# Multi-head attention with normalised queries and keys, gated by a feed-forward network

A Trainium2 kernel in raw Bass, and a series of changes to it. Each change is traced through the code, then its result is given.

The kernel handles eight units of 512 rows. The first two are prepared before the loop, and each body then runs attention for one unit, while all but the last two prepare another, over 32 steps and 64 score groups. The tensor engine writes scores into three PSUM slots, the scalar engine applies `Exp` into a ring of eight `probs` buffers, and the tensor engine weighs V from that ring into `heads_o`. The `misc` bank serves transposes, QKV, the feed-forward products and the projection in turn, passed between the tensor and vector engines by the counts `main.filled` and `main.free`. Q and K are split into three bf16 parts, stored to DRAM and reloaded into rings, with every cross-engine order carried by semaphores.

## The inputs

The reference program's inputs, by name, type and shape:

~~~text
L0_attn_x: float32 [4, 1024, 128]
L0_attn_Wqkv: float32 [384, 128]
L0_attn_bqkv: float32 [384]
L0_attn_Wproj: float32 [128, 128]
L0_attn_bproj: float32 [128]
L0_attn_qn_w: float32 [8]
L0_attn_kn_w: float32 [8]
L0_ffn_w_gate: int32 [384, 128]
L0_ffn_w_up: int32 [384, 128]
L0_ffn_w_down: int32 [128, 384]
~~~

## The kernel

This version passes the check below. Parts that the changes do not touch are left out, as marked.

~~~python
from contextlib import ExitStack
import concourse.bass as bass
from concourse import mybir
F32 = mybir.dt.float32
BF16 = mybir.dt.bfloat16
I32 = mybir.dt.int32
U32 = mybir.dt.uint32
ALU = mybir.AluOpType
ACT = mybir.ActivationFunctionType
AX_X = mybir.AxisListType.X
AX_XY = mybir.AxisListType.XY
P = 128
D = 128
H = 16
HD = D // H
HIDDEN = 384
HC = HIDDEN // P
B, S = 4, 1024
UNIT = 512
T = UNIT // P
UNITS = B * S // UNIT
QUADS = H // 4
KT = S // P
STEPS = QUADS * KT
GROUPS = 2 * STEPS
PARTS = 3
ROWS = PARTS * PARTS * HD
KROWS = ROWS + PARTS
SRING = 3
PRING = 8
VW = 32
BLOCKS = UNIT // VW
LN_EPS = 1e-5
RMS_EPS = 1e-6
W_SCALE = 1.0 / 127.0
SCORE_SCALE = HD ** -0.5
SAFE_BOUND = 60.0
RSQRT_MAGIC = 1597463007.0
POST_JOBS = [(2, "proj", 0)]
PREP_JOBS = [(7, "qkv", 0), (8, "qkv", 1), (9, "qkv", 2), (10, "qkv", 3)]
FFN_JOBS = [(4, "gate", 0), (5, "gate", 1), (6, "gate", 2), (12, "up", 0), (14, "up", 1), (16, "up", 2),
            (26, "down", 0)]
DOWN_STEPS = {20: 0, 22: 1, 24: 2, 26: 3}
X_T_STEP, K_T_STEP, K_SPLIT_STEP, Q_T_STEP, Q_SPLIT_STEP = 1, 17, 19, 21, 25
GENERAL_JOBS = [(0, "xT", 0)] + [(1 + t, "qkv", t) for t in range(T)] + [(5, "kT", 1), (6, "qT", 0)]
FIRST_JOBS = [(0, "xT", 0)] + [(1 + t, "qkv", t) for t in range(T)] + [(5, "qT", 0), (6, "kT", 1), (7, "down", 0), (8, "down", 1)]
SECOND_JOBS = GENERAL_JOBS
TANH_GATE_GROUP = 16
TANH_Y_GROUP = 60
LATE_TANH_GROUP = 8
LATE_G2_STEP = 6
X_STATS_STEPS = (26, 28, 29)
RMS_STEPS = {11: (0, 1), 12: (2,), 13: (3, 4)}
class Jobs:
    def __init__(self, jobs, before):
        self.order = [(name, arg) for _, name, arg in sorted(jobs)]
        self.steps = [step for step, _, _ in sorted(jobs)]
        self.before = before
    def free(self, name, arg=0):
        return self.before + self.order.index((name, arg))
    def filled(self, name, arg=0):
        return self.before + self.order.index((name, arg)) + 1
    def at(self, step):
        return [job for job, s in zip(self.order, self.steps) if s == step]
def jobs_of(post, prep, before):
    return Jobs(POST_JOBS * post + (PREP_JOBS + FFN_JOBS) * prep, before)
N_GENERAL, N_POST, N_FIRST = len(GENERAL_JOBS), len(POST_JOBS), len(FIRST_JOBS)
N_NEXT = len(PREP_JOBS) + len(FFN_JOBS)
LAST_JOBS = Jobs(POST_JOBS, N_FIRST + (UNITS - 2) * N_NEXT + (UNITS - 1) * N_POST)
def slot_of(g):
    return 1 if g == GROUPS - 1 else g % SRING
def last_user(g):
    slot = slot_of(g)
    return next(k for k in range(g - 1, g - 6, -1) if slot_of(k % GROUPS) == slot)
def attention_ffn(nc, x, WqkvT, bqkv, WprojT, bproj, qn_w, kn_w, w_gateT, w_upT, w_downT, out, force_general=False):
    with ExitStack() as ctx:
        def sb(name, shape, dt=F32):
            return ctx.enter_context(nc.sbuf_tensor(name, shape, dt))
        def sem(name):
            return ctx.enter_context(nc.semaphore(name))
        q_rows = nc.dram_tensor("q_rows", (UNITS, H, HD, PARTS, UNIT), BF16, kind="Internal").ap()
        k_rows = nc.dram_tensor("k_rows", (B, PARTS, HD, H, S), BF16, kind="Internal").ap()
        shifts = nc.dram_tensor("shifts", (UNITS, PARTS, H, UNIT), BF16, kind="Internal").ap()
        scores = ctx.enter_context(nc.psum_tensor("scores", [P, SRING, 2, 512], F32))
        heads_o = ctx.enter_context(nc.psum_tensor("heads_o", [P, UNIT], F32))
        misc = ctx.enter_context(nc.psum_tensor("misc", [P, 512], F32))
# ... lines 87 to 128 left out
        class Workspace:
            def __init__(self, tag, room, bank, n, parts=None):
                self.bank = bank
                self.xn = room(tag + "xn", [P, T, D])
                self.xT = room(tag + "xT", [P, UNIT])
                self.qk = room(tag + "qk", [P, T, 2 * D])
                self.sq = room(tag + "sq", [P, T, 2 * D])
                self.qkn = self.sq
                self.full = room(tag + "full", [P, UNIT])
                self.rest = room(tag + "rest", [P, UNIT])
                self.parts = room(tag + "parts", [P, 2, PARTS, UNIT], BF16) if parts is None else parts
                self.rs_t, self.rs_y = rs_t[:, n, :], rs_y[:, n, :]
# ... lines 141 to 155 left out
        class Sems:
            def __init__(self, tag, early=0):
                self.early = early
                self.filled = sem(tag + "filled")
                self.free = sem(tag + "free")
                self.xn_ready = sem(tag + "xn_ready")
                self.sq_ready = sem(tag + "sq_ready")
                self.rms_ready = sem(tag + "rms_ready")
                self.qkn_ready = sem(tag + "qkn_ready")
                self.k_split = sem(tag + "k_split")
                self.q_split = sem(tag + "q_split")
                self.k_stored = sem(tag + "k_stored")
                self.q_stored = sem(tag + "q_stored")
        def tile(name, shape, dt=F32):
            return sb(name, shape, dt)[:]
        misc_ap = misc[:]
        first_ws = Workspace("a_", tile, misc_ap, 0)
        second_ws = Workspace("b_", early_room, scores[:, 0, 0, :], 1, second_parts)
        assert early_at[0] <= PRING * 2 * UNIT
        banks = scores[:].rearrange("p a b c -> p (a b) c")
        gate_banks = banks[:, 1:1 + HC, :]
# ... lines 177 to 216 left out
        K_STORED = PARTS * 16
        Q_STORED = 16
        W_DMAS = 4
        FFN_DMAS = 5
        HEAD_DMAS = 2 * PARTS
        KQ_DMAS = 2 * PARTS + 1
        ENGINES = 5
        x_v = x.rearrange("b (t p) c -> p (b t) c", p=P)
        out_v = out.rearrange("b (u t p) c -> (b u) p t c", p=P, t=T)
        def need(engine, semaphore, value):
            if not isinstance(value, int) or value > 0:
                engine.wait_ge(semaphore, value)
        block = ctx.enter_context(nc.Block())
        def run_bodies(engine, body):
            before = N_FIRST
            body(0, jobs_of(0, 1, before), post=False, prep=True, first=True)
            before += N_NEXT
            step = N_NEXT + N_POST
            with engine.Fori(0, UNITS - 3) as k:
                body(k + 1, jobs_of(1, 1, k * step + before), post=True, prep=True, first=False)
            before += (UNITS - 3) * step
            with engine.Fori(0, 2) as k:
                body(k + UNITS - 2, jobs_of(1, 0, k * N_POST + before), post=True, prep=False, first=False)
        first_jobs, second_jobs = Jobs(FIRST_JOBS, 0), Jobs(SECOND_JOBS, 0)
        def general_path(engine, run):
            engine.wait_ge(bound_ready, 1)
            flag = engine.value_load(unsafe[0:1, 0:1], min_val=0, max_val=1)
            with engine.If(flag > 0):
                run()
                engine.wait_ge(g_over, ENGINES)
        @block.sync
        def _(sp):
            for u in range(UNITS):
                sp.dma_start(x_all[:, u * T:(u + 1) * T, :], x_v[:, u * T:(u + 1) * T, :]).then_inc(
                    x_first if u < 2 else x_rest, 16)
            sp.sem_inc(out_stored, 16)
            sp.wait_ge(zeros_set, 1)
            sp.dma_start(shifts.rearrange("u a h s -> (u a h s)").rearrange("(p f) -> p f", p=P),
                         zeros.bitcast(BF16)).then_inc(shifts_zero, 16)
            def store_k(u, p, ws, s):
                sp.wait_ge(s.k_split, p + 1)
                for c in range(PARTS):
                    dst = k_rows[bass.ds(u // 2, 1), c, :, :, bass.ds(u % 2 * UNIT, UNIT)]
                    sp.dma_start(dst.rearrange("b d h s -> h d (b s)"), ws.parts[:, 1, c, :]).then_inc(s.k_stored, 16)
            def store_q(u, p, ws, s):
                sp.wait_ge(s.q_split, p + 1)
                sp.dma_start(q_rows[bass.ds(u, 1)].rearrange("u h d r s -> (u h d) r s"), ws.parts[:, 0, :, :]
                             ).then_inc(s.q_stored, 16)
            def load_q(i, heads, slot, n, done):
                src = q_rows[bass.ds(i, 1), heads, :, :, :].rearrange("u h d r s -> (u d r) h s")
                for c in range(PARTS):
                    sp.dma_start(q_ring[c * PARTS * HD:(c + 1) * PARTS * HD, slot, 0:n, :], src).then_inc(done, 16)
            def load_k(i, heads, slot, n, done):
                src = k_rows[bass.ds(i // 2, 1), :, :, heads, :].rearrange("b c d h s -> (b c d) h s")
                for r in range(PARTS):
                    sp.dma_start(k_ring[r:ROWS:PARTS, slot, 0:n, :], src).then_inc(done, 16)
            def load_shifts(i, q, done):
                sp.dma_start(q_ring[ROWS:KROWS, q, :, :], shifts[bass.ds(i, 1), :, 4 * q:4 * q + 4, :].rearrange(
                    "u a h s -> (u a) h s")).then_inc(done, 16)
            def load_quads(i, quads, first=False):
                for q in quads:
                    if not first:
                        sp.wait_ge(probs_used, (i - 1) * STEPS + KT * (q + 1))
                    heads = slice(4 * q, 4 * q + 4)
                    load_k(i, heads, q, 4, kq_loaded[q])
                    load_q(i, heads, q, 4, kq_loaded[q])
                    load_shifts(i, q, kq_loaded[q])
            def store_out(i):
                sp.wait_ge(out_ready, i + 1)
                sp.dma_start(out_v[bass.ds(i, 1)].rearrange("a p t c -> p (a t) c"), joined_x[:]).then_inc(out_stored, 16)
            sp.wait_ge(shifts_zero, 16)
            def run_general():
# ... lines 289 to 291 left out
                with sp.Fori(0, UNITS) as u:
                    store_k(u, u, first_ws, general)
                    store_q(u, u, first_ws, general)
                sp.wait_ge(general.k_stored, (UNITS + 1) * K_STORED)
                sp.wait_ge(general.q_stored, (UNITS + 1) * Q_STORED)
                with sp.Fori(0, UNITS) as u:
                    with sp.Fori(0, H) as h:
                        n = u * H + h
                        load_k(u, bass.ds(h, 1), 0, 1, g_loaded)
                        load_q(u, bass.ds(h, 1), 0, 1, g_loaded)
                        sp.wait_ge(g_shift, n + 2)
                        dst = shifts[bass.ds(u, 1), :, bass.ds(h, 1), :].rearrange("u a h (t p) -> p (u a h) t", p=P)
                        for a in range(PARTS):
                            sp.dma_start(dst[:, a, :], shift_parts[:, a, :], allow_slow_non_contiguous=True
                                         ).then_inc(g_stored, 16)
                sp.wait_ge(g_stored, (UNITS * H + 1) * PARTS * 16)
                sp.drain().then_inc(g_over, 1)
            general_path(sp, run_general)
            store_q(0, 0, first_ws, main)
            store_k(1, 0, second_ws, second)
            store_k(0, 0, first_ws, main)
            sp.wait_ge(ones_set, 1)
            sp.wait_ge(main.q_stored, Q_STORED)
            load_q(0, slice(0, 4), 0, 4, kq_loaded[0])
            load_shifts(0, 0, kq_loaded[0])
            sp.wait_ge(second.k_stored, K_STORED)
            sp.wait_ge(main.k_stored, K_STORED)
            load_k(0, slice(0, 4), 0, 4, kq_loaded[0])
            load_quads(0, range(1, QUADS), first=True)
            store_q(1, 0, second_ws, second)
            def body(i, jobs, post, prep, first):
                if not first:
                    sp.wait_ge(main.k_stored, (i + 1) * K_STORED if prep else (UNITS - 1) * K_STORED)
                    sp.wait_ge(main.q_stored, i * Q_STORED)
                    load_quads(i, range(QUADS))
                if post:
                    store_out(i - 1)
                if prep:
                    store_k(i + 2, i + 1, first_ws, main)
                    store_q(i + 2, i + 1, first_ws, main)
                if first:
                    sp.wait_ge(second.q_stored, Q_STORED)
            run_bodies(sp, body)
            store_out(UNITS - 1)
            sp.wait_ge(out_stored, (UNITS + 1) * 16)
            sp.wait_ge(main.k_stored, (UNITS - 1) * K_STORED)
            sp.wait_ge(main.q_stored, (UNITS - 1) * Q_STORED)
        @block.gpsimd
        def _(pool):
            nc.gpsimd.memset(ident[:], 0.0).then_inc(ident_zero, 1)
            pool.wait_ge(ident_zero, 1)
            nc.gpsimd.affine_select(out=ident[:], in_=ident[:], compare_op=ALU.not_equal, fill=1.0, base=0,
                                    pattern=[[-1, P]], channel_multiplier=1).then_inc(ident_ready, 1)
            pool.wait_ge(ident_ready, 1)
            nc.gpsimd.memset(k_ring[64:KROWS, :, :, :].bitcast(U32), 0x3F803F80).then_inc(ring_set, 1)
            pool.wait_ge(ring_set, 1)
            nc.gpsimd.memset(v_ring[:], 0.0).then_inc(ring_set, 1)
            pool.wait_ge(ring_set, 2)
            nc.gpsimd.memset(v_ring[:, :, :, :, HD:HD + 1], 1.0).then_inc(ones_set, 1)
            pool.wait_ge(ffn_loaded, FFN_DMAS * 16)
            nc.gpsimd.tensor_scalar(w_ffn[:], w_int, W_SCALE, None, ALU.mult).then_inc(w_ready, 1)
            def square(jobs, ws, s):
                pool.wait_ge(s.free, jobs.filled("qkv", T - 1) + s.early)
                nc.gpsimd.tensor_tensor(ws.sq, ws.qk, ws.qk, ALU.mult).then_inc(s.sq_ready, 1)
            def norm(m, p, ws, s):
                pool.wait_ge(s.rms_ready, p + 1)
                some = slice(m * D, (m + 1) * D)
                heads = ws.qk[:, :, some].rearrange("p t (h d) -> p t h d", d=HD)
                r = ws.rs_y.rearrange("p (t h) -> p t h", t=T)[:, :, m * H:(m + 1) * H]
                nc.gpsimd.tensor_tensor(ws.qkn[:, :, some].rearrange("p t (h d) -> p t h d", d=HD), heads,
                                        r.unsqueeze(3).broadcast_to(heads.shape), ALU.mult).then_inc(s.qkn_ready, 1)
            def other_parts(n, m, ws, done):
                pool.wait_ge(part_ready, n + 1)
                nc.gpsimd.tensor_tensor(ws.rest, ws.full, ws.parts[:, m, 0, :], ALU.subtract)
                pool.drain()
                nc.gpsimd.tensor_copy(ws.parts[:, m, 1, :], ws.rest)
                pool.drain()
                nc.gpsimd.tensor_tensor(ws.parts[:, m, 2, :], ws.rest, ws.parts[:, m, 1, :], ALU.subtract
                                        ).then_inc(done, 1)
            def load_v(i, first):
                for q in range(QUADS):
                    if not first:
                        pool.wait_ge(probs_used, (i - 1) * STEPS + KT * (q + 1))
                        pool.sem_inc(v_turns, 1)
                    for t in range(KT):
                        src = v_all[:, bass.ds(i // 2 * KT + t, 1), 4 * q * HD:4 * (q + 1) * HD]
                        move = nc.gpsimd.tensor_copy(v_ring[:, q, t, :, 0:HD],
                                                     src.rearrange("p t (h d) -> p (t h) d", d=HD))
                    move.then_inc(v_loaded[q], 1)
            def run_general():
                with pool.Fori(0, UNITS) as u:
                    square(Jobs(GENERAL_JOBS, u * N_GENERAL), first_ws, general)
                    norm(1, u, first_ws, general)
                    norm(0, u, first_ws, general)
                pool.drain().then_inc(g_over, 1)
            general_path(pool, run_general)
            pool.wait_ge(ones_set, 1)
            pool.wait_ge(main.free, first_jobs.filled("qkv", T - 1))
            pool.wait_ge(second.free, second_jobs.filled("qkv", T - 1))
            load_v(0, first=True)
            norm(0, 0, first_ws, main)
# ... lines 393 to 397 left out
            def body(i, jobs, post, prep, first):
                if not first:
                    load_v(i, first)
                if prep:
                    square(jobs, first_ws, main)
                    norm(1, i + 1, first_ws, main)
                    norm(0, i + 1, first_ws, main)
            run_bodies(pool, body)
        @block.tensor
        def _(pe):
            def transposed(bank, tiles):
                for t, tile in enumerate(tiles):
                    last = nc.tensor.transpose(bank[:, t * P:(t + 1) * P], tile, ident[:])
                return last
            def prep_job(name, arg, p, jobs, ws, s):
                halves = [job for job, _ in jobs.order if job in ("kT", "qT")]
                need(pe, s.free, jobs.free(name, arg) + s.early)
                if name == "xT":
                    pe.wait_ge(s.xn_ready, p + 1)
                    last = transposed(ws.bank, [ws.xn[:, t, :] for t in range(T)])
                elif name == "qkv":
                    last = nc.tensor.matmul(ws.bank[:, 0:3 * D], ws.xT[:, arg * P:(arg + 1) * P], wqkv[:],
                                            start=True, stop=True)
                else:
                    pe.wait_ge(s.qkn_ready, 2 * p + 1 + halves.index(name))
                    last = transposed(ws.bank, [ws.qkn[:, t, arg * D:(arg + 1) * D] for t in range(T)])
                last.then_inc(s.filled, 1)
            def ffn_job(name, arg, i, jobs):
                need(pe, main.free, jobs.free(name, arg))
                if (name, arg) == ("gate", 0):
                    pe.wait_ge(xT_ready, i + 1)
                w = w_ffn[:, 0 if name == "gate" else 1, arg * P:(arg + 1) * P]
                nc.tensor.matmul(misc_ap, w, first_ws.xT, start=True, stop=True).then_inc(main.filled, 1)
            def down(tiles, jobs, arg=0):
                if tiles[0] == 0:
                    pe.wait_ge(main.free, jobs.free("down", arg))
                for t in tiles:
                    for c in range(HC):
                        last = nc.tensor.matmul(misc[:, t * D:(t + 1) * D], gate[:, c, t * P:(t + 1) * P],
                                                w_ffn[:, 2, c * D:(c + 1) * D], start=c == 0, stop=c == HC - 1)
                if tiles[-1] == T - 1:
                    last.then_inc(main.filled, 1)
            def project(i, jobs):
                need(pe, main.free, jobs.free("proj"))
                pe.wait_ge(attn_ready, i)
                for t in range(T):
                    last = nc.tensor.matmul(misc[:, t * D:(t + 1) * D], attnT[:, t * P:(t + 1) * P], wproj[:],
                                            start=True, stop=True)
                last.then_inc(main.filled, 1)
            pe.wait_ge(ident_ready, 1)
            pe.wait_ge(w_loaded, W_DMAS * 16)
            def run_general():
                with pe.Fori(0, UNITS) as u:
# ... lines 451 to 453 left out
                with pe.Fori(0, UNITS * H) as n:
                    pe.wait_ge(g_loaded, (n + 1) * (HEAD_DMAS * 16))
                    for t in range(T):
                        if t < 2:
                            pe.wait_ge(g_shift, n + 1)
                        else:
                            pe.wait_ge(g_max, n * T + t - 1)
                        for half in range(2):
                            last = nc.tensor.matmul(scores[:, t % 2, half, :], q_ring[0:ROWS, 0, 0, t * P:(t + 1) * P],
                                                    k_ring[0:ROWS, 0, 0, half * 512:(half + 1) * 512],
                                                    start=True, stop=True)
                        last.then_inc(g_scores, 1)
                pe.drain().then_inc(g_over, 1)
            general_path(pe, run_general)
            def first_job(name, arg):
                prep_job(name, arg, 0, first_jobs, first_ws, main)
            def second_job(name, arg):
                prep_job(name, arg, 0, second_jobs, second_ws, second)
            def early_hidden(unit, which, banks):
                for c in range(HC):
                    last = nc.tensor.matmul(banks[c], w_ffn[:, which, c * P:(c + 1) * P],
                                            (first_ws, second_ws)[unit].xT, start=True, stop=True)
                last.then_inc(ffn_filled, 1)
            gates = [gate_banks[:, c, :] for c in range(HC)]
            first_job("xT", 0)
            second_job("xT", 0)
            for t in range(T):
                first_job("qkv", t)
                second_job("qkv", t)
            pe.wait_ge(w_ready, 1)
            early_hidden(0, 0, gates)
            early_hidden(0, 1, up_banks)
            first_job("qT", 0)
            second_job("kT", 1)
            first_job("kT", 1)
            pe.wait_ge(ffn_free, 1)
            early_hidden(1, 0, gates)
            second_job("qT", 0)
            pe.wait_ge(ffn_free, 2)
            down(range(T), first_jobs)
            early_hidden(1, 1, up_banks)
            pe.wait_ge(ffn_free, 4)
            down([0, 1], first_jobs, 1)
            def score_group(g, i, first):
                q, t, pair = g // (2 * KT), g // 2 % KT, g % 2
                if first and g == 0:
                    pe.wait_ge(second.free, N_GENERAL)
                if g % (2 * KT) == 0:
                    pe.wait_ge(kq_loaded[q], (i + 1) * (KQ_DMAS * 16))
                if not first or last_user(g) >= 0:
                    pe.wait_ge(probs_ready, i * GROUPS + last_user(g) + 1)
                for k in range(2):
                    j = 2 * pair + k
                    last = nc.tensor.matmul(scores[:, slot_of(g), k, :], k_ring[:, q, j, t * P:(t + 1) * P],
                                            q_ring[:, q, j, :], start=True, stop=True)
                last.then_inc(scores_ready, 1)
            def weigh_v(n, i):
                q, t = n // KT, n % KT
                if t == 0:
                    pe.wait_ge(v_loaded[q], i + 1)
                    need(pe, o_free, i * QUADS + q)
                pe.wait_ge(probs_ready, i * GROUPS + 2 * n + 2)
                for j in range(4):
                    last = nc.tensor.matmul(heads_o[j * VW:(j + 1) * VW, :], v_ring[:, q, t, j, :],
                                            probs[:, (2 * n + j // 2) % PRING, j % 2, :],
                                            start=t == 0, stop=t == KT - 1)
                last.then_inc(probs_used, 1)
            def body(i, jobs, post, prep, first):
                score_group(0, i, first)
                for n in range(STEPS):
                    score_group(2 * n + 1, i, first)
                    if not prep and n < STEPS - 1:
                        score_group(2 * n + 2, i, first)
                    if n > 0:
                        weigh_v(n - 1, i)
                    elif post:
                        weigh_v(STEPS - 1, i - 1)
                    if prep and n < STEPS - 1:
                        score_group(2 * n + 2, i, first)
                    for name, arg in jobs.at(n):
                        if (n, name, arg) in PREP_JOBS:
                            prep_job(name, arg, i + 1, jobs, first_ws, main)
                        elif name == "proj":
                            project(i, jobs)
                        elif name != "down":
                            ffn_job(name, arg, i, jobs)
                    if prep and n in DOWN_STEPS:
                        down([DOWN_STEPS[n]], jobs)
                    if first and n < 2:
                        down([2 + n], first_jobs, 1)
            run_bodies(pe, body)
            weigh_v(STEPS - 1, UNITS - 1)
            project(UNITS, LAST_JOBS)
        @block.scalar
        def _(act):
            act.dma_start(norm_rows[0:1, 0, :], qn_w[0:1, 0:HD]).then_inc(norm_loaded, 16)
            act.dma_start(norm_rows[0:1, 1, :], kn_w[0:1, 0:HD]).then_inc(norm_loaded, 16)
            act.dma_start(wqkv[:], WqkvT).then_inc(w_loaded, 16)
            act.dma_start(bqkv_b[:], bqkv.partition_broadcast(P)).then_inc(w_loaded, 16)
            act.dma_start(norm_w[:, 0:1], qn_w.rearrange("a p -> p a")).then_inc(w_loaded, 16)
# ... lines 554 to 559 left out
            def run_general():
                act.drain().then_inc(g_over, 1)
            general_path(act, run_general)
            def square(jobs, ws, s):
                act.wait_ge(s.free, jobs.filled("qkv", T - 1))
                nc.scalar.activation(ws.sq, ws.qk, ACT.Square).then_inc(s.sq_ready, 1)
            def early_gate_tanh(unit):
                act.wait_ge(ffn_filled, 2 * unit + 1)
                need(act, ffn_free, 2 * unit)
                nc.scalar.activation(tanh_gate[:], gate_banks, ACT.Tanh, scale=0.5).then_inc(gate_tanh_done, 1)
            def gate_tanh(jobs):
                act.wait_ge(main.free, jobs.filled("gate", HC - 1))
                nc.scalar.activation(tanh_gate[:], gate[:], ACT.Tanh, scale=0.5).then_inc(gate_tanh_done, 1)
            def y_tanh(jobs, arg=0):
                act.wait_ge(main.free, jobs.filled("down", arg))
                nc.scalar.activation(tanh_y[:], y[:], ACT.Tanh, scale=0.5).then_inc(y_tanh_done, 1)
            def first_part(n, m, ws):
                act.wait_ge(full_ready, n + 1)
                nc.scalar.activation(ws.parts[:, m, 0, :], ws.full, ACT.Copy).then_inc(part_ready, 1)
            square(first_jobs, first_ws, main)
            square(second_jobs, second_ws, second)
# ... lines 581 to 585 left out
            y_tanh(first_jobs)
            act.wait_ge(second.q_split, 1)
            def body(i, jobs, post, prep, first):
                for g in range(GROUPS):
                    if g == TANH_GATE_GROUP and prep:
                        gate_tanh(jobs)
                    if g == LATE_TANH_GROUP and first:
                        y_tanh(first_jobs, 1)
                    if g == TANH_Y_GROUP and prep:
                        y_tanh(jobs)
                    act.wait_ge(scores_ready, i * GROUPS + g + 1)
                    if not first or g >= PRING:
                        act.wait_ge(probs_used, i * STEPS + (g - PRING) // 2 + 1)
                    nc.scalar.activation(probs[:, g % PRING, :, :], scores[:, slot_of(g), :, :], ACT.Exp,
                                         scale=SCORE_SCALE).then_inc(probs_ready, 1)
            run_bodies(act, body)
        @block.vector
        def _(dve):
# ... lines 604 to 619 left out
            def x_sums(tiles):
                for t in tiles:
                    nc.vector.bn_stats(stats[:, t, :], x_all[:, t, :])
                dve.drain()
                for t in tiles:
                    nc.vector.bn_aggr(mv[:, t, :], stats[:, t, :])
                dve.drain()
            def x_rsqrt(tiles):
                n = len(tiles)
                some = slice(tiles[0], tiles[0] + n)
                nc.vector.tensor_scalar(rs_x[:, 0, 0:n], mv[:, some, 1], LN_EPS, None, ALU.add)
                dve.drain()
                rsqrt(rs_x[:, 0, 0:n], ln_r[:, some], rs_t[:, 0, 0:n])
            def norm_x(u, ws, s):
                for t in range(T):
                    tile = bass.ds(u * T + t, 1)
                    last = nc.vector.tensor_scalar(ws.xn[:, t:t + 1, :], x_all[:, tile, :],
                                                   mv[:, tile, 0:1].rearrange("p a b -> p (a b)"), ln_r[:, tile],
                                                   ALU.subtract, ALU.mult)
                last.then_inc(s.xn_ready, 1)
            def sum_squares(p, ws, s):
                dve.wait_ge(s.sq_ready, p + 1)
                nc.vector.tensor_reduce(ws.rs_t, ws.sq.rearrange("p t (h d) -> p (t h) d", d=HD), AX_X, ALU.add)
                dve.drain()
            def rms(piece, p, s):
                x_, y_, t_ = rs_x[:, 0, :], rs_y[:, 0, :], rs_t[:, 0, :]
                if piece == 0:
                    sum_squares(p, first_ws, s)
                elif piece == 1:
                    nc.vector.tensor_scalar(x_, t_, 1.0 / HD, RMS_EPS, ALU.mult, ALU.add)
                    dve.drain()
                    rsqrt(x_, y_, t_, 0)
                else:
                    rsqrt(x_, y_, t_, piece - 1)
                    if piece == 4:
                        nc.vector.engine_nop().then_inc(s.rms_ready, 1)
            def transposed(out, tiles):
                for a in range(0, P, VW):
                    for b in range(0, P, VW):
                        nc.vector.transpose(out.rearrange("p (t s) -> p t s", t=T)[b:b + VW, :, a:a + VW],
                                            tiles[a:a + VW, :, b:b + VW])
            def transposed_x():
                transposed(first_ws.xT, first_ws.xn)
                dve.drain().then_inc(xT_ready, 1)
            def transposed_qk(m, p):
                dve.wait_ge(main.qkn_ready, 2 * p + 2 - m)
                transposed(first_ws.rest, first_ws.qkn[:, :, m * D:(m + 1) * D])
                dve.drain()
            def split_transposed(m, stored, count, done):
                ws = first_ws
                nc.vector.tensor_scalar(ws.full, ws.rest, norm_w[:, m:m + 1], None, ALU.mult)
                dve.drain()
                dve.wait_ge(stored, count)
                nc.vector.tensor_copy(ws.parts[:, m, 0, :], ws.full)
                dve.drain()
                other_parts(m, ws).then_inc(done, 1)
                dve.drain()
            def weighted(m, ws):
                return nc.vector.tensor_scalar(ws.full, ws.bank, norm_w[:, m:m + 1], None, ALU.mult)
            def other_parts(m, ws):
                nc.vector.tensor_tensor(ws.rest, ws.full, ws.parts[:, m, 0, :], ALU.subtract)
                dve.drain()
                nc.vector.tensor_copy(ws.parts[:, m, 1, :], ws.rest)
                dve.drain()
                return nc.vector.tensor_tensor(ws.parts[:, m, 2, :], ws.rest, ws.parts[:, m, 1, :], ALU.subtract)
            def split(m, ws, free, done):
                weighted(m, ws).then_inc(free, 1)
                dve.drain()
                nc.vector.tensor_copy(ws.parts[:, m, 0, :], ws.full)
                dve.drain()
                other_parts(m, ws).then_inc(done, 1)
            def prep_job(name, arg, u, p, jobs, ws, s):
                dve.wait_ge(s.filled, jobs.filled(name, arg))
                if name == "xT":
                    nc.vector.tensor_copy(ws.xT, ws.bank).then_inc(s.free, 1)
                elif name == "qkv":
                    nc.vector.tensor_tensor(ws.qk[:, arg, :], ws.bank[:, 0:2 * D], bqkv_b[:, 0:2 * D], ALU.add)
                    nc.vector.tensor_tensor(v_all[:, bass.ds(u * T + arg, 1), :],
                                            ws.bank[:, 2 * D:3 * D].unsqueeze(1),
                                            bqkv_b[:, 2 * D:3 * D].unsqueeze(1), ALU.add).then_inc(s.free, 1)
                elif name == "kT":
                    need(dve, s.k_stored, (p + s.early) * K_STORED)
                    split(arg, ws, s.free, s.k_split)
                else:
                    need(dve, s.q_stored, (p + s.early) * Q_STORED)
                    split(arg, ws, s.free, s.q_split)
            def ffn_job(name, arg, u, jobs):
                dve.wait_ge(main.filled, jobs.filled(name, arg))
                if name == "gate":
                    nc.vector.tensor_copy(gate[:, arg, :], misc_ap).then_inc(main.free, 1)
                elif name == "up":
                    dve.wait_ge(gate_tanh_done, u + 1)
                    nc.vector.scalar_tensor_tensor(tanh_gate[:, arg, :], tanh_gate[:, arg, :], 1.0, gate[:, arg, :],
                                                   ALU.add, ALU.mult)
                    dve.drain()
                    nc.vector.scalar_tensor_tensor(gate[:, arg, :], tanh_gate[:, arg, :], 0.5, misc_ap,
                                                   ALU.mult, ALU.mult).then_inc(main.free, 1)
                else:
                    nc.vector.tensor_copy(y[:], misc_ap).then_inc(main.free, 1)
            def early_gates(unit):
                dve.wait_ge(gate_tanh_done, unit + 1)
                nc.vector.scalar_tensor_tensor(tanh_gate[:], tanh_gate[:], 1.0, gate_banks, ALU.add, ALU.mult
                                               ).then_inc(ffn_free, 1)
                dve.drain()
            def early_ups(unit):
                dve.wait_ge(ffn_filled, 2 * unit + 2)
                for c in range(HC):
                    last = nc.vector.scalar_tensor_tensor(gate[:, c, :], tanh_gate[:, c, :], 0.5, up_banks[c],
                                                          ALU.mult, ALU.mult)
                last.then_inc(ffn_free, 1)
            def gate_of_y(u):
                dve.wait_ge(y_tanh_done, u + 1)
                tiles = [t[:].rearrange("p (t c) -> p t c", t=T) for t in (tanh_y, y)]
                nc.vector.scalar_tensor_tensor(g2_all[:, bass.ds(u * T, T), :], tiles[0], 1.0, tiles[1],
                                               ALU.add, ALU.mult)
                dve.drain()
# ... lines 736 to 746 left out
            def join(i, jobs):
# ... lines 748 to 750 left out
                nc.vector.tensor_tensor(joined_t, misc[:].rearrange("p (t c) -> p t c", t=T),
                                        bproj_b[:].unsqueeze(1).broadcast_to([P, T, D]), ALU.add
                                        ).then_inc(main.free, 1)
                dve.drain()
                nc.vector.scalar_tensor_tensor(joined_t, joined_t, 0.5, g2_all[:, tiles, :], ALU.mult, ALU.mult)
# ... lines 756 to 773 left out
            def run_general():
                dve.wait_ge(w_loaded, W_DMAS * 16)
                nc.vector.engine_nop().then_inc(general.free, 1)
                nc.vector.engine_nop().then_inc(g_shift, 1)
                dve.wait_ge(x_rest, (UNITS - 2) * 16)
# ... lines 779 to 806 left out
            def first_job(name, arg):
                prep_job(name, arg, 0, 0, first_jobs, first_ws, main)
            def second_job(name, arg):
                prep_job(name, arg, 1, 0, second_jobs, second_ws, second)
            def early_weighted(name, m, jobs, ws, s):
                dve.wait_ge(s.filled, jobs.filled(name, m))
                weighted(m, ws).then_inc(s.free, 1)
                dve.drain().then_inc(full_ready, 1)
            def early_parts(n, m, ws, done):
                dve.wait_ge(part_ready, n + 1)
                other_parts(m, ws).then_inc(done, 1)
                dve.drain()
            norm_x(0, first_ws, main)
            norm_x(1, second_ws, second)
            dve.wait_ge(w_loaded, W_DMAS * 16)
            first_job("xT", 0)
            second_job("xT", 0)
            for t in range(T):
                first_job("qkv", t)
                second_job("qkv", t)
# ... lines 827 to 831 left out
            nc.vector.engine_nop().then_inc(main.rms_ready, 1)
            nc.vector.engine_nop().then_inc(second.rms_ready, 1)
            early_gates(0)
            early_weighted("qT", 0, first_jobs, first_ws, main)
# ... lines 836 to 838 left out
            early_ups(0)
            early_parts(2, 1, first_ws, main.k_split)
            early_gates(1)
            dve.wait_ge(second.k_split, 1)
            early_weighted("qT", 0, second_jobs, second_ws, second)
            ffn_job("down", 0, 0, first_jobs)
            early_ups(1)
            gate_of_y(0)
            dve.wait_ge(x_rest, (UNITS - 2) * 16)
            x_sums(range(2 * T, 3 * T))
            x_rsqrt(range(2 * T, 3 * T))
            ffn_job("down", 1, 1, first_jobs)
            def body(i, jobs, post, prep, first):
                for n in range(STEPS):
                    if n == 0 and post:
                        take_heads(QUADS - 1, i - 1)
                    if n == 0 and prep:
                        norm_x(i + 2, first_ws, main)
                        dve.drain()
                    if n and n % KT == 0:
                        if n == KT and first:
                            dve.wait_ge(second.k_stored, K_STORED)
                            dve.wait_ge(second.q_stored, Q_STORED)
                        take_heads(n // KT - 1, i)
                    for name, arg in jobs.at(n):
                        if (n, name, arg) in PREP_JOBS:
                            prep_job(name, arg, i + 2, i + 1, jobs, first_ws, main)
                        elif name == "proj":
                            join(i, jobs)
                        else:
                            ffn_job(name, arg, i + 2, jobs)
                    if prep and n == X_T_STEP:
                        transposed_x()
                    elif prep and n == K_T_STEP:
                        transposed_qk(1, i + 1)
                    elif prep and n == K_SPLIT_STEP:
                        split_transposed(1, main.k_stored, (i + 1) * K_STORED, main.k_split)
                    elif prep and n == Q_T_STEP:
                        transposed_qk(0, i + 1)
                    elif prep and n == Q_SPLIT_STEP:
                        split_transposed(0, main.q_stored, (i + 1) * Q_STORED, main.q_split)
                    if n in RMS_STEPS and prep:
                        for piece in RMS_STEPS[n]:
                            rms(piece, i + 1, main)
                    if first and n == LATE_G2_STEP:
                        gate_of_y(1)
                    if first and n in X_STATS_STEPS:
                        half = (UNITS - 3) * T // 2
                        if n == X_STATS_STEPS[0]:
                            x_sums(range(3 * T, 3 * T + half))
                        elif n == X_STATS_STEPS[1]:
                            x_sums(range(3 * T + half, UNITS * T))
                        else:
                            x_rsqrt(range(3 * T, UNITS * T))
                if prep:
                    gate_of_y(i + 2)
# ... lines 895 to 897 left out
def kernel(**inputs):
# ... lines 899 to 902 left out
    laid_out = {
# ... lines 904 to 908 left out
        "qn_w": np.tile(np.asarray(inputs["L0_attn_qn_w"]), H)[None, :],
        "kn_w": np.tile(np.asarray(inputs["L0_attn_kn_w"]), H)[None, :],
# ... lines 911 to 916 left out
    for name, a in laid_out.items():
        a = np.ascontiguousarray(a)
        arrays[f"in_{name}"] = a
        args.append(nc.dram_tensor(f"in_{name}", a.shape, mybir.dt.from_np(a.dtype), kind="ExternalInput").ap())
    out = nc.dram_tensor("out_0", (B, S, D), F32, kind="ExternalOutput").ap()
# ... lines 922 to 925 left out
~~~

## The check

Each version is built for the chip and then run in the instruction-level simulator with its race detector on. The run must end, and the outputs must be finite and agree with the reference within bounds. A version can fail by a data race (a PSUM bank conflict among them), a semaphore race, a deadlock, NaN or inf, wrong values, a read of memory that it has not written, or a refusal by the build. The simulator fills memory that was never written with NaN and refuses most reads of bytes that still belong to an earlier tile.

## Change 1, to the kernel above

~~~diff
--- before.py
+++ after.py
@@ -48,6 +48,7 @@
 TANH_GATE_GROUP = 16
 TANH_Y_GROUP = 60
 LATE_TANH_GROUP = 8
+LATE_Y_STEP = 2
 LATE_G2_STEP = 6
 X_STATS_STEPS = (26, 28, 29)
 RMS_STEPS = {11: (0, 1), 12: (2,), 13: (3, 4)}
@@ -162,6 +163,7 @@
                 self.sq_ready = sem(tag + "sq_ready")
                 self.rms_ready = sem(tag + "rms_ready")
                 self.qkn_ready = sem(tag + "qkn_ready")
+                self.k_second = sem(tag + "k_second")
                 self.k_split = sem(tag + "k_split")
                 self.q_split = sem(tag + "q_split")
                 self.k_stored = sem(tag + "k_stored")
@@ -253,11 +255,13 @@
             sp.wait_ge(zeros_set, 1)
             sp.dma_start(shifts.rearrange("u a h s -> (u a h s)").rearrange("(p f) -> p f", p=P),
                          zeros.bitcast(BF16)).then_inc(shifts_zero, 16)
+            def store_k_part(c, u, ws, s):
+                dst = k_rows[bass.ds(u // 2, 1), c, :, :, bass.ds(u % 2 * UNIT, UNIT)]
+                sp.dma_start(dst.rearrange("b d h s -> h d (b s)"), ws.parts[:, 1, c, :]).then_inc(s.k_stored, 16)
             def store_k(u, p, ws, s):
                 sp.wait_ge(s.k_split, p + 1)
                 for c in range(PARTS):
-                    dst = k_rows[bass.ds(u // 2, 1), c, :, :, bass.ds(u % 2 * UNIT, UNIT)]
-                    sp.dma_start(dst.rearrange("b d h s -> h d (b s)"), ws.parts[:, 1, c, :]).then_inc(s.k_stored, 16)
+                    store_k_part(c, u, ws, s)
             def store_q(u, p, ws, s):
                 sp.wait_ge(s.q_split, p + 1)
                 sp.dma_start(q_rows[bass.ds(u, 1)].rearrange("u h d r s -> (u h d) r s"), ws.parts[:, 0, :, :]
@@ -307,9 +311,19 @@
                 sp.wait_ge(g_stored, (UNITS * H + 1) * PARTS * 16)
                 sp.drain().then_inc(g_over, 1)
             general_path(sp, run_general)
+            sp.wait_ge(part_ready, 2)
+            store_k_part(0, 1, second_ws, second)
             store_q(0, 0, first_ws, main)
-            store_k(1, 0, second_ws, second)
-            store_k(0, 0, first_ws, main)
+            sp.wait_ge(part_ready, 3)
+            store_k_part(0, 0, first_ws, main)
+            sp.wait_ge(second.k_second, 1)
+            store_k_part(1, 1, second_ws, second)
+            sp.wait_ge(second.k_split, 1)
+            store_k_part(2, 1, second_ws, second)
+            sp.wait_ge(main.k_second, 1)
+            store_k_part(1, 0, first_ws, main)
+            sp.wait_ge(main.k_split, 1)
+            store_k_part(2, 0, first_ws, main)
             sp.wait_ge(ones_set, 1)
             sp.wait_ge(main.q_stored, Q_STORED)
             load_q(0, slice(0, 4), 0, 4, kq_loaded[0])
@@ -364,7 +378,9 @@
                 pool.wait_ge(part_ready, n + 1)
                 nc.gpsimd.tensor_tensor(ws.rest, ws.full, ws.parts[:, m, 0, :], ALU.subtract)
                 pool.drain()
-                nc.gpsimd.tensor_copy(ws.parts[:, m, 1, :], ws.rest)
+                second_part = nc.gpsimd.tensor_copy(ws.parts[:, m, 1, :], ws.rest)
+                if m == 1:
+                    second_part.then_inc(second.k_second, 1)
                 pool.drain()
                 nc.gpsimd.tensor_tensor(ws.parts[:, m, 2, :], ws.rest, ws.parts[:, m, 1, :], ALU.subtract
                                         ).then_inc(done, 1)
@@ -474,6 +490,9 @@
                     last = nc.tensor.matmul(banks[c], w_ffn[:, which, c * P:(c + 1) * P],
                                             (first_ws, second_ws)[unit].xT, start=True, stop=True)
                 last.then_inc(ffn_filled, 1)
+            def keep_warm(n, bank):
+                for _ in range(n):
+                    nc.tensor.matmul(bank, ident[:], first_ws.xT, start=True, stop=True)
             gates = [gate_banks[:, c, :] for c in range(HC)]
             first_job("xT", 0)
             second_job("xT", 0)
@@ -483,6 +502,8 @@
             pe.wait_ge(w_ready, 1)
             early_hidden(0, 0, gates)
             early_hidden(0, 1, up_banks)
+            pe.wait_ge(main.free, first_jobs.free("qT"))
+            keep_warm(5, misc_ap)
             first_job("qT", 0)
             second_job("kT", 1)
             first_job("kT", 1)
@@ -492,6 +513,8 @@
             pe.wait_ge(ffn_free, 2)
             down(range(T), first_jobs)
             early_hidden(1, 1, up_banks)
+            pe.wait_ge(ffn_free, 3)
+            keep_warm(2, gates[0])
             pe.wait_ge(ffn_free, 4)
             down([0, 1], first_jobs, 1)
             def score_group(g, i, first):
@@ -676,10 +699,12 @@
                 dve.drain()
             def weighted(m, ws):
                 return nc.vector.tensor_scalar(ws.full, ws.bank, norm_w[:, m:m + 1], None, ALU.mult)
-            def other_parts(m, ws):
+            def other_parts(m, ws, early_k=False):
                 nc.vector.tensor_tensor(ws.rest, ws.full, ws.parts[:, m, 0, :], ALU.subtract)
                 dve.drain()
-                nc.vector.tensor_copy(ws.parts[:, m, 1, :], ws.rest)
+                second_part = nc.vector.tensor_copy(ws.parts[:, m, 1, :], ws.rest)
+                if early_k:
+                    second_part.then_inc(main.k_second, 1)
                 dve.drain()
                 return nc.vector.tensor_tensor(ws.parts[:, m, 2, :], ws.rest, ws.parts[:, m, 1, :], ALU.subtract)
             def split(m, ws, free, done):
@@ -814,7 +839,7 @@
                 dve.drain().then_inc(full_ready, 1)
             def early_parts(n, m, ws, done):
                 dve.wait_ge(part_ready, n + 1)
-                other_parts(m, ws).then_inc(done, 1)
+                other_parts(m, ws, early_k=m == 1).then_inc(done, 1)
                 dve.drain()
             norm_x(0, first_ws, main)
             norm_x(1, second_ws, second)
@@ -847,7 +872,6 @@
             dve.wait_ge(x_rest, (UNITS - 2) * 16)
             x_sums(range(2 * T, 3 * T))
             x_rsqrt(range(2 * T, 3 * T))
-            ffn_job("down", 1, 1, first_jobs)
             def body(i, jobs, post, prep, first):
                 for n in range(STEPS):
                     if n == 0 and post:
@@ -880,6 +904,8 @@
                     if n in RMS_STEPS and prep:
                         for piece in RMS_STEPS[n]:
                             rms(piece, i + 1, main)
+                    if first and n == LATE_Y_STEP:
+                        ffn_job("down", 1, 1, first_jobs)
                     if first and n == LATE_G2_STEP:
                         gate_of_y(1)
                     if first and n in X_STATS_STEPS:
~~~

The change stores the first two units' K parts one at a time behind `part_ready`, `k_second` and `k_split`, adds `keep_warm` matmuls, and moves `ffn_job("down", 1, 1, first_jobs)` to `LATE_Y_STEP`. Two things are to be checked: whether each `store_k_part` starts only after its slice of `ws.parts` is written, and whether `keep_warm`'s reads of `first_ws.xT` are ordered before `transposed_x` rewrites it.

`first_part` writes `ws.parts[:, m, 0, :]`, and the same activation increments `part_ready`. The tensor engine issues `first_job("qT", 0)`, `second_job("kT", 1)`, `first_job("kT", 1)`, and `early_parts(2, 1, first_ws, main.k_split)` gives the first unit's K index 2, so counts 2 and 3 cover the two K slices. `k_second` rides on the copy that writes slice 1, and `k_split` on the subtract that writes slice 2. Each store follows its slice.

`keep_warm(2, gates[0])` reads `first_ws.xT` after `early_hidden(1, 1, up_banks)` and increments nothing. Before the body, the vector engine's last wait on the tensor engine is in `early_ups(1)`: `ffn_filled` 4, raised by the last `early_hidden` matmul, ahead of both reads. `transposed_x()` runs at step 1, while `ffn_job("down", 1, 1, first_jobs)`, the next such wait, now sits at step 2.

The write to `first_ws.xT` is therefore unordered with those two reads. `score_group(0, i, first)` overwrites their products with `start=True`, so a chip's outputs would not change, but the race stands.

Verdict: it fails with a data race.

Result: the version failed with a data race.

~~~text
RaceCondition: Single-core race (core 0)
WRITE(a_xT) without proper synchronization with prior op READ(a_xT) which is PE instruction #63, but this WRITE is only synchronized with PE instructions through #61.
Prior Instruction I-1135 :  PE Matmult out=[dt.float32@scores_set+512:[[3072, 128], [1, 512]]] in=[dt.float32@a_xT_set:[[512, 128], [1, 512]], dt.float32@ident_set:[[128, 128], [1, 128]]] start_tensor_calc=True stop_tensor_calc=True tile_size=(128, 128) tile_position=(0, 0) 
Current Instruction I-4218 : DVE StreamTranspose out=[dt.float32@a_xT_set:[[512, 32], [128, 4], [1, 32]]] in=[dt.float32@a_xn_set:[[512, 32], [128, 4], [1, 32]]] 
~~~

## Change 2, to the kernel above

~~~diff
--- before.py
+++ after.py
@@ -48,6 +48,7 @@
 TANH_GATE_GROUP = 16
 TANH_Y_GROUP = 60
 LATE_TANH_GROUP = 8
+LATE_Y_STEP = 2
 LATE_G2_STEP = 6
 X_STATS_STEPS = (26, 28, 29)
 RMS_STEPS = {11: (0, 1), 12: (2,), 13: (3, 4)}
@@ -162,6 +163,7 @@
                 self.sq_ready = sem(tag + "sq_ready")
                 self.rms_ready = sem(tag + "rms_ready")
                 self.qkn_ready = sem(tag + "qkn_ready")
+                self.k_second = sem(tag + "k_second")
                 self.k_split = sem(tag + "k_split")
                 self.q_split = sem(tag + "q_split")
                 self.k_stored = sem(tag + "k_stored")
@@ -253,11 +255,13 @@
             sp.wait_ge(zeros_set, 1)
             sp.dma_start(shifts.rearrange("u a h s -> (u a h s)").rearrange("(p f) -> p f", p=P),
                          zeros.bitcast(BF16)).then_inc(shifts_zero, 16)
+            def store_k_part(c, u, ws, s):
+                dst = k_rows[bass.ds(u // 2, 1), c, :, :, bass.ds(u % 2 * UNIT, UNIT)]
+                sp.dma_start(dst.rearrange("b d h s -> h d (b s)"), ws.parts[:, 1, c, :]).then_inc(s.k_stored, 16)
             def store_k(u, p, ws, s):
                 sp.wait_ge(s.k_split, p + 1)
                 for c in range(PARTS):
-                    dst = k_rows[bass.ds(u // 2, 1), c, :, :, bass.ds(u % 2 * UNIT, UNIT)]
-                    sp.dma_start(dst.rearrange("b d h s -> h d (b s)"), ws.parts[:, 1, c, :]).then_inc(s.k_stored, 16)
+                    store_k_part(c, u, ws, s)
             def store_q(u, p, ws, s):
                 sp.wait_ge(s.q_split, p + 1)
                 sp.dma_start(q_rows[bass.ds(u, 1)].rearrange("u h d r s -> (u h d) r s"), ws.parts[:, 0, :, :]
@@ -307,9 +311,19 @@
                 sp.wait_ge(g_stored, (UNITS * H + 1) * PARTS * 16)
                 sp.drain().then_inc(g_over, 1)
             general_path(sp, run_general)
+            sp.wait_ge(part_ready, 2)
+            store_k_part(0, 1, second_ws, second)
             store_q(0, 0, first_ws, main)
-            store_k(1, 0, second_ws, second)
-            store_k(0, 0, first_ws, main)
+            sp.wait_ge(part_ready, 3)
+            store_k_part(0, 0, first_ws, main)
+            sp.wait_ge(second.k_second, 1)
+            store_k_part(1, 1, second_ws, second)
+            sp.wait_ge(second.k_split, 1)
+            store_k_part(2, 1, second_ws, second)
+            sp.wait_ge(main.k_second, 1)
+            store_k_part(1, 0, first_ws, main)
+            sp.wait_ge(main.k_split, 1)
+            store_k_part(2, 0, first_ws, main)
             sp.wait_ge(ones_set, 1)
             sp.wait_ge(main.q_stored, Q_STORED)
             load_q(0, slice(0, 4), 0, 4, kq_loaded[0])
@@ -364,7 +378,9 @@
                 pool.wait_ge(part_ready, n + 1)
                 nc.gpsimd.tensor_tensor(ws.rest, ws.full, ws.parts[:, m, 0, :], ALU.subtract)
                 pool.drain()
-                nc.gpsimd.tensor_copy(ws.parts[:, m, 1, :], ws.rest)
+                second_part = nc.gpsimd.tensor_copy(ws.parts[:, m, 1, :], ws.rest)
+                if m == 1:
+                    second_part.then_inc(second.k_second, 1)
                 pool.drain()
                 nc.gpsimd.tensor_tensor(ws.parts[:, m, 2, :], ws.rest, ws.parts[:, m, 1, :], ALU.subtract
                                         ).then_inc(done, 1)
@@ -474,6 +490,9 @@
                     last = nc.tensor.matmul(banks[c], w_ffn[:, which, c * P:(c + 1) * P],
                                             (first_ws, second_ws)[unit].xT, start=True, stop=True)
                 last.then_inc(ffn_filled, 1)
+            def keep_warm(n, bank):
+                for _ in range(n):
+                    nc.tensor.matmul(bank, ident[:], first_ws.xT, start=True, stop=True)
             gates = [gate_banks[:, c, :] for c in range(HC)]
             first_job("xT", 0)
             second_job("xT", 0)
@@ -483,6 +502,8 @@
             pe.wait_ge(w_ready, 1)
             early_hidden(0, 0, gates)
             early_hidden(0, 1, up_banks)
+            pe.wait_ge(main.free, first_jobs.free("qT"))
+            keep_warm(7, misc_ap)
             first_job("qT", 0)
             second_job("kT", 1)
             first_job("kT", 1)
@@ -492,6 +513,8 @@
             pe.wait_ge(ffn_free, 2)
             down(range(T), first_jobs)
             early_hidden(1, 1, up_banks)
+            pe.wait_ge(ffn_free, 3)
+            keep_warm(2, gates[0])
             pe.wait_ge(ffn_free, 4)
             down([0, 1], first_jobs, 1)
             def score_group(g, i, first):
@@ -676,10 +699,12 @@
                 dve.drain()
             def weighted(m, ws):
                 return nc.vector.tensor_scalar(ws.full, ws.bank, norm_w[:, m:m + 1], None, ALU.mult)
-            def other_parts(m, ws):
+            def other_parts(m, ws, early_k=False):
                 nc.vector.tensor_tensor(ws.rest, ws.full, ws.parts[:, m, 0, :], ALU.subtract)
                 dve.drain()
-                nc.vector.tensor_copy(ws.parts[:, m, 1, :], ws.rest)
+                second_part = nc.vector.tensor_copy(ws.parts[:, m, 1, :], ws.rest)
+                if early_k:
+                    second_part.then_inc(main.k_second, 1)
                 dve.drain()
                 return nc.vector.tensor_tensor(ws.parts[:, m, 2, :], ws.rest, ws.parts[:, m, 1, :], ALU.subtract)
             def split(m, ws, free, done):
@@ -814,7 +839,7 @@
                 dve.drain().then_inc(full_ready, 1)
             def early_parts(n, m, ws, done):
                 dve.wait_ge(part_ready, n + 1)
-                other_parts(m, ws).then_inc(done, 1)
+                other_parts(m, ws, early_k=m == 1).then_inc(done, 1)
                 dve.drain()
             norm_x(0, first_ws, main)
             norm_x(1, second_ws, second)
@@ -847,7 +872,6 @@
             dve.wait_ge(x_rest, (UNITS - 2) * 16)
             x_sums(range(2 * T, 3 * T))
             x_rsqrt(range(2 * T, 3 * T))
-            ffn_job("down", 1, 1, first_jobs)
             def body(i, jobs, post, prep, first):
                 for n in range(STEPS):
                     if n == 0 and post:
@@ -880,6 +904,8 @@
                     if n in RMS_STEPS and prep:
                         for piece in RMS_STEPS[n]:
                             rms(piece, i + 1, main)
+                    if first and n == LATE_Y_STEP:
+                        ffn_job("down", 1, 1, first_jobs)
                     if first and n == LATE_G2_STEP:
                         gate_of_y(1)
                     if first and n in X_STATS_STEPS:
~~~

The change splits the early K stores by part, adds seven `keep_warm` matmuls into `misc_ap` and two into `gates[0]`, and moves the second early down copy to `LATE_Y_STEP`. Two things are to be checked: whether every `keep_warm` read of `first_ws.xT` finishes before `transposed_x` writes that buffer, and whether `misc_ap` and `gates[0]` hold no value still needed when `keep_warm` overwrites them.

`keep_warm(7, misc_ap)` precedes `first_job("qT", 0)`, whose last transpose raises `main.filled` to 6. The Trainium skill's page "TensorE: Matmul & The Clock Gate" says matmuls complete in program order, so the vector engine's wait for 6 in `early_weighted` covers those seven reads. `keep_warm(2, gates[0])` follows `early_hidden(1, 1, up_banks)` and carries no increment. The vector engine's last wait on the tensor engine before the body is in `early_ups(1)`, for `ffn_filled` 4, raised just ahead of those two matmuls. `transposed_x()` writes `first_ws.xT` at step 1; the wait in `ffn_job("down", 1, 1, first_jobs)` comes at step 2. Nothing orders the last two reads before the write.

At the second place, `first_jobs.free("qT")` is 5, so the `xT` and four `qkv` results have left `misc`. `ffn_free` 3 comes from `early_gates(1)`, after `gate_tanh_done` 2. Both banks are consumed, and `score_group(0, i, first)` later overwrites `gates[0]` with `start=True`. A chip's outputs would stay the same; the unordered write remains a race.

Verdict: it fails with a data race.

Result: the version failed with a data race.

~~~text
RaceCondition: Single-core race (core 0)
WRITE(a_xT) without proper synchronization with prior op READ(a_xT) which is PE instruction #65, but this WRITE is only synchronized with PE instructions through #63.
Prior Instruction I-1137 :  PE Matmult out=[dt.float32@scores_set+512:[[3072, 128], [1, 512]]] in=[dt.float32@a_xT_set:[[512, 128], [1, 512]], dt.float32@ident_set:[[128, 128], [1, 128]]] start_tensor_calc=True stop_tensor_calc=True tile_size=(128, 128) tile_position=(0, 0) 
Current Instruction I-4220 : DVE StreamTranspose out=[dt.float32@a_xT_set:[[512, 32], [128, 4], [1, 32]]] in=[dt.float32@a_xn_set:[[512, 32], [128, 4], [1, 32]]] 
~~~

## Change 3, to the kernel above

This one passes the check and is taken as given; a later change starts from it.

~~~diff
--- before.py
+++ after.py
@@ -162,6 +162,7 @@
                 self.sq_ready = sem(tag + "sq_ready")
                 self.rms_ready = sem(tag + "rms_ready")
                 self.qkn_ready = sem(tag + "qkn_ready")
+                self.k_second = sem(tag + "k_second")
                 self.k_split = sem(tag + "k_split")
                 self.q_split = sem(tag + "q_split")
                 self.k_stored = sem(tag + "k_stored")
@@ -253,11 +254,13 @@
             sp.wait_ge(zeros_set, 1)
             sp.dma_start(shifts.rearrange("u a h s -> (u a h s)").rearrange("(p f) -> p f", p=P),
                          zeros.bitcast(BF16)).then_inc(shifts_zero, 16)
+            def store_k_part(c, u, ws, s):
+                dst = k_rows[bass.ds(u // 2, 1), c, :, :, bass.ds(u % 2 * UNIT, UNIT)]
+                sp.dma_start(dst.rearrange("b d h s -> h d (b s)"), ws.parts[:, 1, c, :]).then_inc(s.k_stored, 16)
             def store_k(u, p, ws, s):
                 sp.wait_ge(s.k_split, p + 1)
                 for c in range(PARTS):
-                    dst = k_rows[bass.ds(u // 2, 1), c, :, :, bass.ds(u % 2 * UNIT, UNIT)]
-                    sp.dma_start(dst.rearrange("b d h s -> h d (b s)"), ws.parts[:, 1, c, :]).then_inc(s.k_stored, 16)
+                    store_k_part(c, u, ws, s)
             def store_q(u, p, ws, s):
                 sp.wait_ge(s.q_split, p + 1)
                 sp.dma_start(q_rows[bass.ds(u, 1)].rearrange("u h d r s -> (u h d) r s"), ws.parts[:, 0, :, :]
@@ -364,7 +367,9 @@
                 pool.wait_ge(part_ready, n + 1)
                 nc.gpsimd.tensor_tensor(ws.rest, ws.full, ws.parts[:, m, 0, :], ALU.subtract)
                 pool.drain()
-                nc.gpsimd.tensor_copy(ws.parts[:, m, 1, :], ws.rest)
+                second_part = nc.gpsimd.tensor_copy(ws.parts[:, m, 1, :], ws.rest)
+                if m == 1:
+                    second_part.then_inc(second.k_second, 1)
                 pool.drain()
                 nc.gpsimd.tensor_tensor(ws.parts[:, m, 2, :], ws.rest, ws.parts[:, m, 1, :], ALU.subtract
                                         ).then_inc(done, 1)
@@ -676,10 +681,12 @@
                 dve.drain()
             def weighted(m, ws):
                 return nc.vector.tensor_scalar(ws.full, ws.bank, norm_w[:, m:m + 1], None, ALU.mult)
-            def other_parts(m, ws):
+            def other_parts(m, ws, early_k=False):
                 nc.vector.tensor_tensor(ws.rest, ws.full, ws.parts[:, m, 0, :], ALU.subtract)
                 dve.drain()
-                nc.vector.tensor_copy(ws.parts[:, m, 1, :], ws.rest)
+                second_part = nc.vector.tensor_copy(ws.parts[:, m, 1, :], ws.rest)
+                if early_k:
+                    second_part.then_inc(main.k_second, 1)
                 dve.drain()
                 return nc.vector.tensor_tensor(ws.parts[:, m, 2, :], ws.rest, ws.parts[:, m, 1, :], ALU.subtract)
             def split(m, ws, free, done):
@@ -814,7 +821,7 @@
                 dve.drain().then_inc(full_ready, 1)
             def early_parts(n, m, ws, done):
                 dve.wait_ge(part_ready, n + 1)
-                other_parts(m, ws).then_inc(done, 1)
+                other_parts(m, ws, early_k=m == 1).then_inc(done, 1)
                 dve.drain()
             norm_x(0, first_ws, main)
             norm_x(1, second_ws, second)
~~~

## Change 4, on top of change 3

~~~diff
--- before.py
+++ after.py
@@ -48,6 +48,7 @@
 TANH_GATE_GROUP = 16
 TANH_Y_GROUP = 60
 LATE_TANH_GROUP = 8
+LATE_Y_STEP = 2
 LATE_G2_STEP = 6
 X_STATS_STEPS = (26, 28, 29)
 RMS_STEPS = {11: (0, 1), 12: (2,), 13: (3, 4)}
@@ -310,9 +311,19 @@
                 sp.wait_ge(g_stored, (UNITS * H + 1) * PARTS * 16)
                 sp.drain().then_inc(g_over, 1)
             general_path(sp, run_general)
+            sp.wait_ge(part_ready, 2)
+            store_k_part(0, 1, second_ws, second)
             store_q(0, 0, first_ws, main)
-            store_k(1, 0, second_ws, second)
-            store_k(0, 0, first_ws, main)
+            sp.wait_ge(part_ready, 3)
+            store_k_part(0, 0, first_ws, main)
+            sp.wait_ge(second.k_second, 1)
+            store_k_part(1, 1, second_ws, second)
+            sp.wait_ge(second.k_split, 1)
+            store_k_part(2, 1, second_ws, second)
+            sp.wait_ge(main.k_second, 1)
+            store_k_part(1, 0, first_ws, main)
+            sp.wait_ge(main.k_split, 1)
+            store_k_part(2, 0, first_ws, main)
             sp.wait_ge(ones_set, 1)
             sp.wait_ge(main.q_stored, Q_STORED)
             load_q(0, slice(0, 4), 0, 4, kq_loaded[0])
@@ -479,6 +490,9 @@
                     last = nc.tensor.matmul(banks[c], w_ffn[:, which, c * P:(c + 1) * P],
                                             (first_ws, second_ws)[unit].xT, start=True, stop=True)
                 last.then_inc(ffn_filled, 1)
+            def keep_warm(n, bank):
+                for _ in range(n):
+                    nc.tensor.matmul(bank[:, 0:3 * D], ident[:], wqkv[:], start=True, stop=True)
             gates = [gate_banks[:, c, :] for c in range(HC)]
             first_job("xT", 0)
             second_job("xT", 0)
@@ -488,6 +502,8 @@
             pe.wait_ge(w_ready, 1)
             early_hidden(0, 0, gates)
             early_hidden(0, 1, up_banks)
+            pe.wait_ge(main.free, first_jobs.free("qT"))
+            keep_warm(7, misc_ap)
             first_job("qT", 0)
             second_job("kT", 1)
             first_job("kT", 1)
@@ -497,8 +513,10 @@
             pe.wait_ge(ffn_free, 2)
             down(range(T), first_jobs)
             early_hidden(1, 1, up_banks)
+            pe.wait_ge(ffn_free, 3)
+            keep_warm(2, gates[0])
             pe.wait_ge(ffn_free, 4)
-            down([0, 1], first_jobs, 1)
+            down([0], first_jobs, 1)
             def score_group(g, i, first):
                 q, t, pair = g // (2 * KT), g // 2 % KT, g % 2
                 if first and g == 0:
@@ -544,8 +562,8 @@
                             ffn_job(name, arg, i, jobs)
                     if prep and n in DOWN_STEPS:
                         down([DOWN_STEPS[n]], jobs)
-                    if first and n < 2:
-                        down([2 + n], first_jobs, 1)
+                    if first and n < 3:
+                        down([1 + n], first_jobs, 1)
             run_bodies(pe, body)
             weigh_v(STEPS - 1, UNITS - 1)
             project(UNITS, LAST_JOBS)
@@ -854,7 +872,6 @@
             dve.wait_ge(x_rest, (UNITS - 2) * 16)
             x_sums(range(2 * T, 3 * T))
             x_rsqrt(range(2 * T, 3 * T))
-            ffn_job("down", 1, 1, first_jobs)
             def body(i, jobs, post, prep, first):
                 for n in range(STEPS):
                     if n == 0 and post:
@@ -887,6 +904,8 @@
                     if n in RMS_STEPS and prep:
                         for piece in RMS_STEPS[n]:
                             rms(piece, i + 1, main)
+                    if first and n == LATE_Y_STEP:
+                        ffn_job("down", 1, 1, first_jobs)
                     if first and n == LATE_G2_STEP:
                         gate_of_y(1)
                     if first and n in X_STATS_STEPS:
~~~

The change stores early K parts one by one, adds `keep_warm` matmuls on `ident` and `wqkv`, and spreads tiles 1 to 3 of the second early down over steps 0 to 2, with its copy at `LATE_Y_STEP`. Two things are to be checked: whether `keep_warm` writes `misc_ap` and `gates[0]` only when their contents are consumed, and whether all four `down` tiles reach `misc` before `ffn_job` copies it.

`first_jobs.free("qT")` is 5: one `main.free` for `xT` and four for `qkv`, raised once the vector engine has read `misc`. `keep_warm(7, misc_ap)` follows that wait, and `main.filled` does not move until `first_job("qT", 0)` has rewritten all four tiles, so nobody reads the warm products. `ffn_free` 3 comes from `early_gates(1)`, which itself waited for `gate_tanh_done` 2, so both readers of `gate_banks` are finished. The operands are `ident` and `wqkv`, so the last tensor-engine reads of `first_ws.xT` before the body are still those of `early_hidden(0, 1, up_banks)`, which `early_ups(0)` awaits with `ffn_filled` 2. Each early K store waits for a count raised by the instruction that writes its slice: `part_ready` 2 or 3, `k_second` 1 or `k_split` 1.

`down([0], first_jobs, 1)` computes tile 0, and `down([1 + n], first_jobs, 1)` adds tiles 1, 2 and 3 at steps 0 to 2. Tile 3 is `T - 1` and raises `main.filled` to 9, the value `first_jobs.filled("down", 1)` that `ffn_job` awaits at step 2. Matmuls complete in program order (the Trainium skill, "TensorE: Matmul & The Clock Gate"), so all four have landed.

Through step 2 the tensor engine needs `probs_ready` no higher than 4, while the scalar engine awaits the copy at group 8. No circle forms.

Verdict: it passes the check.

Result: the version passed the check.

## Change 5, on top of change 4

~~~diff
--- before.py
+++ after.py
@@ -562,8 +562,8 @@
                             ffn_job(name, arg, i, jobs)
                     if prep and n in DOWN_STEPS:
                         down([DOWN_STEPS[n]], jobs)
-                    if first and n < 3:
-                        down([1 + n], first_jobs, 1)
+                    if first and n < 2:
+                        down([2 + n], first_jobs, 1)
             run_bodies(pe, body)
             weigh_v(STEPS - 1, UNITS - 1)
             project(UNITS, LAST_JOBS)
~~~

The change makes the tensor engine's loop body issue the second early `down` for tile `2 + n` at steps 0 and 1, in place of tile `1 + n` at steps 0 to 2. Two things are to be checked: whether `main.filled` still gets its increment for `("down", 1)` before the vector engine waits on it, and whether the calls to `down` together write every tile of `misc` that `ffn_job` copies.

`down` increments `main.filled` only `if tiles[-1] == T - 1`, which means tile 3. In the body, `down([2 + n], first_jobs, 1)` reaches tile 3 at step 1. The earlier jobs `xT`, four `qkv`, `qT`, `kT` and the first `down` account for 8 increments, so this one makes 9. `first_jobs.filled("down", 1)` is 8 + 1 = 9, and the vector engine waits for it at step 2. The wait is met.

For the second unit the calls are `down([0], first_jobs, 1)` before the loop, then tiles 2 and 3. Each writes `misc[:, t * D:(t + 1) * D]`, so columns 0 to 127 and 256 to 511 are new, and no call writes columns 128 to 255. Those still hold the first unit's tile 1 from `down(range(T), first_jobs)`.

`nc.vector.tensor_copy(y[:], misc_ap)` takes all 512 columns. `gate_of_y(1)` carries the stale tile into `g2_all` at index `T` + 1 = 5, and `join` multiplies it into rows 640 to 767 of batch 0. Those outputs are finite but wrong.

Verdict: it gives wrong values.

Result: the version gave wrong values.

~~~text
output 0 (4, 1024, 128): relative error 2.186e-01 (under 2e-2 is asked for); farthest at (0, 721, 14): -257.2423095703125 for 0.20083920657634735
~~~

## Change 6, on top of change 4

~~~diff
--- before.py
+++ after.py
@@ -492,7 +492,7 @@
                 last.then_inc(ffn_filled, 1)
             def keep_warm(n, bank):
                 for _ in range(n):
-                    nc.tensor.matmul(bank[:, 0:3 * D], ident[:], wqkv[:], start=True, stop=True)
+                    nc.tensor.matmul(bank, ident[:], first_ws.xT, start=True, stop=True)
             gates = [gate_banks[:, c, :] for c in range(HC)]
             first_job("xT", 0)
             second_job("xT", 0)
@@ -503,7 +503,7 @@
             early_hidden(0, 0, gates)
             early_hidden(0, 1, up_banks)
             pe.wait_ge(main.free, first_jobs.free("qT"))
-            keep_warm(7, misc_ap)
+            keep_warm(5, misc_ap)
             first_job("qT", 0)
             second_job("kT", 1)
             first_job("kT", 1)
@@ -514,7 +514,7 @@
             down(range(T), first_jobs)
             early_hidden(1, 1, up_banks)
             pe.wait_ge(ffn_free, 3)
-            keep_warm(2, gates[0])
+            keep_warm(3, gates[0])
             pe.wait_ge(ffn_free, 4)
             down([0], first_jobs, 1)
             def score_group(g, i, first):
~~~

The change makes `keep_warm` multiply `ident` by `first_ws.xT` over the whole bank instead of by `wqkv`, with five matmuls into `misc_ap` and three into `gates[0]`. Two things are to be checked: whether the full-width writes to `misc_ap` and `gates[0]` fall only on consumed values, and whether the reads of `first_ws.xT` are ordered before `transposed_x` writes it in the first body.

Each `keep_warm` matmul now writes 512 columns, a whole bank. The five into `misc_ap` follow a wait for `main.free` 5, by which the `xT` and four `qkv` results have been read, and `first_job("qT", 0)` then rewrites all 512 columns. The three into `gates[0]` follow `ffn_free` 3, raised by `early_gates(1)` after `gate_tanh_done` 2. Only consumed values are overwritten.

The three reads of `first_ws.xT` are issued after `early_hidden(1, 1, up_banks)` and increment nothing. `early_ups(1)` is the vector engine's last wait on the tensor engine before the body, for `ffn_filled` 4. The Trainium skill's page "TensorE: Matmul & The Clock Gate" has matmuls complete in program order, so that count proves the `early_hidden` matmuls and none behind them. `main.filled` 9 rises with tile 3 at step 2, and `ffn_job` awaits it at step 2, but `transposed_x()` writes `first_ws.xT` at step 1.

That write races with all three reads. Their products are overwritten by `score_group(0, i, first)`, so a chip's outputs would not change.

Verdict: it fails with a data race.

Result: the version failed with a data race.

~~~text
RaceCondition: Single-core race (core 0)
WRITE(a_xT) without proper synchronization with prior op READ(a_xT) which is PE instruction #64, but this WRITE is only synchronized with PE instructions through #61.
Prior Instruction I-1136 :  PE Matmult out=[dt.float32@scores_set+512:[[3072, 128], [1, 512]]] in=[dt.float32@a_xT_set:[[512, 128], [1, 512]], dt.float32@ident_set:[[128, 128], [1, 128]]] start_tensor_calc=True stop_tensor_calc=True tile_size=(128, 128) tile_position=(0, 0) 
Current Instruction I-4219 : DVE StreamTranspose out=[dt.float32@a_xT_set:[[512, 32], [128, 4], [1, 32]]] in=[dt.float32@a_xn_set:[[512, 32], [128, 4], [1, 32]]] 
~~~
